# A change to a kernel

A Trainium2 kernel in raw Bass. Each change is traced through the code before it is run; then its result is given, and at the end why.

## The inputs

From the reference program:

~~~python
kernel_name = 'mk_macaron_d1_jaxref_r4_90f700'
~~~

The reference program's inputs, by name, type and shape:

~~~text
L0_attn_hidden: float32 [4, 1024, 256]
L0_attn_norm1_w: float32 [256]
L0_attn_norm2_w: float32 [256]
L0_attn_g_wq: float32 [256, 256]
L0_attn_g_kv_down: float32 [256, 64]
L0_attn_g_k_up: float32 [64, 64]
L0_attn_g_v_up: float32 [64, 64]
L0_attn_g_wo: float32 [256, 256]
L0_attn_l_wq: float32 [256, 256]
L0_attn_l_wk: float32 [256, 64]
L0_attn_l_wv: float32 [256, 64]
L0_attn_l_wo: float32 [256, 256]
L0_ffn_sim_matrix: float32 [256, 8]
L0_ffn_gates: float32 [8]
L0_ffn_q_proj: float32 [8, 256, 128]
L0_ffn_k_proj: float32 [8, 256, 128]
L0_ffn_v_proj: float32 [8, 256, 128]
L0_ffn_o_proj: float32 [8, 128, 256]
~~~

## The kernel

This version passes the check below. Parts that the changes do not touch are left out, as marked.

~~~python
import concourse.bass as bass
from concourse import mybir
from contextlib import ExitStack
P = 128
B, S, C = 4, 1024, 256
TILES = S // P
CT = C // P
HALF = 512
E, D = 8, 128
H, KVH, HD = 16, 4, 16
LAT = 64
WIN = 64
QK = (H + KVH) * HD
QKV = QK + KVH * HD
GW = LAT + H * HD
LW = QKV
AW = GW + LW + 2 * C
SPAN = P + WIN
XM = 4
PR = 6
STORE = 2
LAG = 2
MASKED = -30000.0
K_ID, K_NEG, K_WIN, K_TRI8, K_COS = 0, 128, 256, 256 + SPAN, 256 + SPAN + 64
K_TRI = K_COS + 4 * 64
K_ALL = K_TRI + 128
F32, F16, F32R, I32 = mybir.dt.float32, mybir.dt.float16, mybir.dt.float32r, mybir.dt.int32
ALU, ACT, AX = mybir.AluOpType, mybir.ActivationFunctionType, mybir.AxisListType
class Mem:
    def __init__(self, nc, ctx):
        def sb(name, shape, dt=F32):
            return ctx.enter_context(nc.sbuf_tensor(name, shape, dt))
        self.const = sb("const", [P, K_ALL])
# ... lines 34 to 39 left out
        self.o_hi = sb("o_hi", [P, E * C], F32R)
        self.o_lo = sb("o_lo", [P, E * C], F32R)
# ... lines 42 to 46 left out
        self.sig = sb("sig", [P, E])
        self.norm_w = sb("norm_w", [P, 2, CT])
        self.xa = sb("xa", [P, TILES, C])
        self.xb = sb("xb", [P, TILES, C])
        self.xn = sb("xn", [P, TILES, C])
# ... lines 52 to 54 left out
        self.stats = sb("stats", [P, TILES, 6])
        self.mv = sb("mv", [P, TILES, 2])
# ... lines 57 to 62 left out
        self.ps = ctx.enter_context(nc.psum_tensor("ps", [P, 8, HALF], F32))
    def at(self, name, word, n, dt=F32):
        words = n // 2 if dt == F16 else n
        assert (word + words) * 4 <= self.arena_bytes, (name, word + words)
        self.views += 1
        return self.nc.alloc_sbuf_tensor_at(f"{name}_{self.views}", [P, n], dt, offset=self.base + 4 * word, align_bytes=4)[:]
    def carve(self, *parts):
        word, views = 0, {}
        for name, n, dt in parts:
            views[name] = self.at(name, word, n, dt)
            word += n // 2 if dt == F16 else n
        return views
class Chain:
    def __init__(self, eng, sem):
        self.eng, self.sem, self.n = eng, sem, 0
    def done(self, ins):
        self.n += 1
        ins.then_inc(self.sem, 1)
    def wait(self):
        self.eng.wait_ge(self.sem, self.n)
    def link(self, ins):
        self.done(ins)
        self.wait()
def semaphores(nc, ctx, stage, names):
    return {name: ctx.enter_context(nc.semaphore(f"{stage}_{name}")) for name in names.split()}
def rsqrt(nc, chain, out, t, x):
    chain.link(nc.vector.tensor_scalar(t.bitcast(I32), x.bitcast(I32), 1, None, ALU.logical_shift_right))
    chain.link(nc.vector.tensor_scalar(out.bitcast(I32), t.bitcast(I32), -1.0, float(0x5F3759DF), ALU.mult, ALU.add))
    for _ in range(3):
        chain.link(nc.vector.scalar_tensor_tensor(t, out, -0.5, out, ALU.mult, ALU.mult))
        chain.link(nc.vector.tensor_tensor(t, t, x, ALU.mult))
        last = nc.vector.scalar_tensor_tensor(out, t, 1.5, out, ALU.add, ALU.mult)
        chain.link(last)
SETUP_SEMS = "x const w0 w1 w2 oo aw misc cast stage hi chain pchain pre sq exp"
def setup(nc, m, q, stored, ins):
    v = m.carve(("wst", 3 * E * CT * D, F32), ("ost", E * C, F32), ("ast", CT * AW, F32),
                ("sim", CT * E, F32), ("sq", CT * E, F32), ("ones", P, F32), ("gt", E, F32), ("rn", E, F32), ("rt", E, F32))
    wst = v["wst"].rearrange("p (w k d) -> p w k d", w=3, d=D)
    ast = v["ast"].rearrange("p (t n) -> p t n", t=CT)
    sim = v["sim"].rearrange("p (t e) -> p t e", t=CT)
    sq = v["sq"].rearrange("p (t e) -> p t e", t=CT)
    ones, gt, rn, rt = v["ones"], v["gt"], v["rn"], v["rt"]
    norm_ps = m.ps[:, 0, 0:E]
    with nc.Block() as block:
# ... lines 107 to 112 stand in the diff
            sp.dma_start(m.norm_w[:, 1, :], ins["L0_attn_norm2_w"].rearrange("(t p) -> p t", p=P),
                         allow_slow_non_contiguous=True).then_inc(q["misc"], 16)
            sp.dma_start(gt, ins["L0_ffn_gates"].partition_broadcast(P)).then_inc(q["misc"], 16)
            for i, n in enumerate(("q", "k", "v")):
# ... lines 117 to 123 stand in the diff
        def _(pool):
            chain = Chain(pool, q["pchain"])
            chain.done(nc.gpsimd.memset(m.zeros16[:], 0.0))
            nc.gpsimd.memset(ones, 1.0).then_inc(q["pre"], 1)
            pool.wait_ge(q["hi"], 4)
            nc.gpsimd.tensor_tensor(m.o_lo[:], v["ost"], m.o_hi[:].bitcast(F32), ALU.subtract)
# ... lines 130 to 137 left out
        def _(act):
            at = 0
            for name, n in (("L0_attn_g_kv_down", LAT), ("L0_attn_g_wq", C), ("L0_attn_l_wq", C), ("L0_attn_l_wk", KVH * HD),
                            ("L0_attn_l_wv", KVH * HD), ("L0_attn_g_wo", C), ("L0_attn_l_wo", C)):
                act.dma_start(ast[:, :, at:at + n], ins[name].rearrange("(t p) n -> p t n", p=P)).then_inc(q["aw"], 16)
                at += n
            act.dma_start(m.kv_up[:, 0:KVH * HD], ins["L0_attn_g_k_up"]).then_inc(q["aw"], 16)
            act.dma_start(m.kv_up[:, KVH * HD:], ins["L0_attn_g_v_up"]).then_inc(q["aw"], 16)
# ... lines 146 to 155 left out
        def _(dve):
            chain = Chain(dve, q["chain"])
            dve.wait_ge(q["misc"], 64)
            nc.vector.tensor_tensor(sq, sim, sim, ALU.mult).then_inc(q["sq"], 1)
            dve.wait_ge(q["const"], 16)
            nc.vector.tensor_copy(m.ident16[:], m.const[:, K_ID:K_ID + P])
            for j in range(2):
                nc.vector.tensor_scalar(m.win16[:, j, :], m.const[:, K_WIN:K_WIN + SPAN], -MASKED, MASKED, ALU.mult, ALU.add)
            nc.vector.tensor_scalar(m.tri16[:], m.const[:, K_TRI:K_TRI + P], -MASKED, MASKED, ALU.mult, ALU.add)
            dve.wait_ge(q["exp"], 1)
            chain.link(nc.vector.tensor_scalar(gt, gt, 1.0, None, ALU.add))
            chain.link(nc.vector.reciprocal(m.sig[:], gt))
            dve.wait_ge(q["stage"], 1)
            chain.link(nc.vector.tensor_scalar(gt, norm_ps, 1e-24, None, ALU.max))
            rsqrt(nc, chain, rn, rt, gt)
# ... lines 171 to 176 stand in the diff
            dve.wait_ge(q["aw"], 16 * 9)
            for t in range(CT):
                for i, (a, n) in enumerate(((0, GW), (GW, LW))):
                    nc.vector.tensor_scalar(ast[:, t, a:a + n], ast[:, t, a:a + n], m.norm_w[:, i, t:t + 1], None,
                                            ALU.mult).then_inc(q["cast"], 1)
            dve.wait_ge(q["hi"], 3)
            nc.vector.tensor_tensor(m.w_lo[:, 2], wst[:, 2], m.w_hi[:, 2].bitcast(F32), ALU.subtract)
            dve.wait_ge(q["hi"], 5)
            nc.vector.tensor_tensor(m.a_lo[:], ast, m.a_hi[:].bitcast(F32), ALU.subtract)
def clear(nc, q):
    ids = [s.num for s in q.values()]
    assert max(ids) - min(ids) == len(ids) - 1
    nc.gpsimd.sem_clear(range(min(ids), max(ids) + 1))
# ... lines 190 to 203 stand in the diff
        done(nc.vector.tensor_scalar(out[:, t, :], x[:, t, :], m.mv[:, t, 0:1], rstd[:, t:t + 1],
                                     ALU.subtract, ALU.mult))
def normed_mean_square(nc, m, chain, out):
    rstd = m.small[:, 1, :]
    chain.link(nc.vector.tensor_tensor(out, m.mv[:, :, 1], rstd, ALU.mult))
    chain.link(nc.vector.tensor_tensor(out, out, rstd, ALU.mult))
def transpose_rows(nc, m, pe, src, h, ct, bank):
    for t in range(4):
        ins = nc.tensor.transpose(m.ps[:, bank, t * P:t * P + P], src[:, 4 * h + t, ct * P:ct * P + P],
                                  m.const[:, K_ID:K_ID + P])
    return ins
def three_pass(nc, out, w_hi, w_lo, x_hi, x_lo, first, last):
    nc.tensor.matmul(out, w_hi, x_hi, start=first, stop=False)
    nc.tensor.matmul(out, w_lo, x_hi, start=False, stop=False)
    return nc.tensor.matmul(out, w_hi, x_lo, start=False, stop=last)
def load_rows(sp, m, sem, x_dram, b):
    for h in range(2):
        sp.dma_start(m.xa[:, 4 * h:4 * h + 4, :],
                     x_dram[bass.ds(b, 1), h * HALF:(h + 1) * HALF, :].rearrange("b (t p) c -> p (b t) c", p=P)).then_inc(sem, 16)
def ffn(nc, m, q, stored, b, x_dram, out_dram, first):
    x, out = (m.xa, m.xb) if first else (m.xb, m.xb)
    v = m.carve(("xmh", XM * CT * HALF, F32R), ("xml", XM * CT * HALF, F32R), ("qt", S, F32), ("kt", S, F32),
                ("vt", HALF, F32), ("v", TILES * D, F32), ("p", 2 * S, F32), ("at_hi", S, F32R), ("at_lo", S, F32R),
                ("m16", TILES * E, F16), ("lg", TILES * E, F32), ("gated", TILES * E, F32), ("mask", TILES * E, F32),
# ... lines 228 to 234 stand in the diff
    vv = v["v"].rearrange("p (t d) -> p t d", t=TILES)
    pp = v["p"].rearrange("p (r n) -> p r n", r=2)
    te = lambda n: v[n].rearrange("p (t e) -> p t e", t=TILES)
    m16, lg, gated, mask, w, w2 = (te(n) for n in ("m16", "lg", "gated", "mask", "w", "w2"))
    qt, kt, vt, at_hi, at_lo, cnt, rsum, nmax, rinv = (v[n] for n in
        ("qt", "kt", "vt", "at_hi", "at_lo", "cnt", "rsum", "nmax", "rinv"))
    lg_t = v["p"][0:E, 0:S]
# ... lines 242 to 248 stand in the diff
    EARLY = 0
    AB = [7, 4]
    score_bank = lambda i: [7, 1][i % 2] if i < 4 else [4, 6][i % 2]
    probs_bank = lambda n: 0 if n < 4 else n % 2
    OB = [1, 0] * (2 * EARLY) + [2, 3] * (8 - 2 * EARLY) + [2, 3, 5, 6] * 4
# ... lines 254 to 256 left out
    before = [sum(len(chunks(j)) for j in range(i)) for i in range(TILES + 1)]
# ... lines 258 to 264 left out
            if name[0] in work:
                work[name[0]](int(name[1]))
    def add_scaled(engine, eng, chain, j):
        part = scaled[:, j % 2]
        eng.wait_ge(q["y"], 4 * j + 4)
        chain.link(engine.tensor_tensor(part[:, 0:2, :], part[:, 0:2, :], part[:, 2:4, :], ALU.add))
        chain.link(engine.tensor_tensor(part[:, 0, :], part[:, 0, :], part[:, 1, :], ALU.add))
        eng.wait_ge(q["z"], 4 * j + 4)
        engine.tensor_tensor(out[:, j, :], out[:, j, :], part[:, 0, :], ALU.add).then_inc(q["res"], 1)
    with nc.Block() as block:
        @block.sync
        def _(sp):
            if not first:
                load_rows(sp, m, q["x"], x_dram, (b + 1) % B)
                for i in range(0, TILES, STORE):
                    sp.wait_ge(q["res"], i + STORE)
                    sp.dma_start(out_dram[bass.ds(b, 1), i * P:(i + STORE) * P, :].rearrange("b (t p) c -> p (b t) c", p=P),
                                 out[:, i:i + STORE, :]).then_inc(stored, 16)
                sp.wait_ge(q["x"], 32)
        @block.vector
        def _(dve):
            chain = Chain(dve, q["chain"])
            layernorm(nc, m, chain, x, m.xn, lambda ins: ins.then_inc(q["xln"], 1))
            normed_mean_square(nc, m, chain, ss)
            chain.link(nc.vector.tensor_scalar(ss, ss, float(C), 1e-24, ALU.mult, ALU.max))
            rsqrt(nc, chain, rn, m.small[:, 4, :], ss)
            for n in range(4):
                h, ct = divmod(n, 2)
                r = slice(h * HALF, (h + 1) * HALF)
# ... lines 294 to 331 stand in the diff
                dve.wait_ge(q["mb"], n + 1)
                if n >= XM:
                    dve.wait_ge(q["qkv"], n - XM + 1)
                mb = ps[:, MB[n % 2], :].unsqueeze(1).to_broadcast([P, CT, HALF])
                for o, i in ((xmh, m.xt_hi), (xml, m.xt_lo)):
                    nc.vector.tensor_tensor(o[:, n % XM], i[:, :, r].bitcast(F32), mb, ALU.mult).then_inc(q["xm"], 1)
            def row_max(i):
# ... lines 339 to 341 left out
                chain.link(nc.vector.tensor_tensor(dg, dg, m.const[:, K_NEG:K_NEG + P], ALU.add))
                nc.vector.tensor_reduce(nmax[:, i:i + 1], sc[:, 0:(i + 1) * P], AX.X, ALU.max, negate=True).then_inc(q["nm"], 1)
# ... lines 344 to 349 left out
            def attended_low(h):
                dve.wait_ge(q["ath"], h + 1)
                r = slice(h * HALF, (h + 1) * HALF)
                nc.vector.tensor_tensor(at_lo[:, r], ps[:, AB[h], :], at_hi[:, r].bitcast(F32), ALU.subtract).then_inc(q["atl"], 1)
            def add_outputs(j):
                dve.wait_ge(q["exp"], j + 1)
                if first and j == 0:
                    dve.wait_ge(stored, 16 * TILES // STORE)
                chain.link(nc.vector.reciprocal(rinv[:, j:j + 1], rsum[:, j:j + 1]))
                nc.vector.tensor_scalar(w2[:, j, :], w[:, j, :], rinv[:, j:j + 1], None, ALU.mult).then_inc(q["w2"], 1)
                dve.wait_ge(q["w2"], j + 1)
                for n, e in enumerate((0, 1, 4, 5)):
                    z = 4 * j + e // 2
                    if n % 2 == 0:
                        dve.wait_ge(q["zz"], z + 1)
                    src = x if e == 0 else out
# ... lines 366 to 383 stand in the diff
            for j in range(TILES - 1):
                add_scaled(nc.gpsimd, pool, chain, j)
        @block.scalar
        def _(act):
            for n in range(4):
                h, ct = divmod(n, 2)
                act.wait_ge(q["tr"], n + 1)
                nc.scalar.copy(m.xt_hi[:, ct, h * HALF:(h + 1) * HALF], ps[:, XB[n], :]).then_inc(q["hi"], 1)
# ... lines 392 to 398 stand in the diff
                act.wait_ge(q["qkv"], E * (h + 1))
                if h:
                    act.wait_ge(q["vt"], 1)
                nc.scalar.activation(qt[:, r], ps[:, QB[0], :], ACT.Copy, scale=float(D) ** -0.5).then_inc(q["ev"], 1)
                nc.scalar.copy(kt[:, r], ps[:, QB[1], :]).then_inc(q["ev"], 1)
# ... lines 404 to 407 left out
            def exponentials(i):
# ... lines 409 to 411 left out
                nc.scalar.activation(pp[:, i % 2, 0:(i + 1) * P], scores_of(i)[:, 0:(i + 1) * P], ACT.Exp, bias=nmax[:, i:i + 1],
                                     accum_out=rsum[:, i:i + 1]).then_inc(q["exp"], 1)
            def attended_high(h):
                act.wait_ge(q["pv"], h + 1)
                nc.scalar.copy(at_hi[:, h * HALF:(h + 1) * HALF], ps[:, AB[h], :]).then_inc(q["ath"], 1)
            def scale_outputs(j):
                act.wait_ge(q["w2"], j + 1)
                if j >= 2:
                    act.wait_ge(q["res"], j - 1)
                for e in (2, 3, 6, 7):
                    z = 4 * j + e // 2
                    if e % 2 == 0:
                        act.wait_ge(q["zz"], z + 1)
                    nc.scalar.activation(scaled[:, j % 2, e // 4 * 2 + e % 2, :], ps[:, OB[z], (e % 2) * C:(e % 2 + 1) * C], ACT.Copy,
                                         scale=w2[:, j, e:e + 1]).then_inc(q["y"], 1)
# ... lines 427 to 433 left out
        def _(pe):
# ... lines 435 to 437 left out
                transpose_rows(nc, m, pe, m.xn, h, ct, XB[n]).then_inc(q["tr"], 1)
            for h in range(2):
                pe.wait_ge(q["lo"], 2 * h + 2)
                for ct in range(CT):
                    r = slice(h * HALF, (h + 1) * HALF)
# ... lines 443 to 455 stand in the diff
                    last = nc.tensor.matmul(ps[:, MB[n % 2], t * P:(t + 1) * P], m16[:, 4 * h + t, e:e + 1].to_broadcast([P, P]),
                                            m.ident16[:], start=True, stop=True)
                last.then_inc(q["mb"], 1)
            def project(n):
# ... lines 460 to 463 left out
                for i in range(3):
                    for ct in range(CT):
                        last = three_pass(nc, ps[:, QB[i], :], m.w_hi[:, i, e * CT + ct], m.w_lo[:, i, e * CT + ct],
                                          xmh[:, n % XM, ct], xml[:, n % XM, ct], e == 0 and ct == 0, e == E - 1 and ct == CT - 1)
                last.then_inc(q["qkv"], 1)
            def values(h):
                pe.wait_ge(q["ev"], 3 * h + 3)
                for t in range(4):
                    last = nc.tensor.transpose(ps[:, VB[h], t * P:(t + 1) * P], vt[:, t * P:(t + 1) * P], m.const[:, K_ID:K_ID + P])
                last.then_inc(q["vt"], 1)
            def scores(i):
# ... lines 475 to 480 left out
                for a in range(0, n, HALF):
                    z = min(n, a + HALF)
                    last = nc.tensor.matmul(ps[:, score_bank(i) + a // HALF, 0:z - a], qt[:, i * P:(i + 1) * P], kt[:, a:z],
                                            start=True, stop=True)
                last.then_inc(q["s"], 1)
            def turn_probs(j):
# ... lines 487 to 492 left out
                for c, (k0, k1) in enumerate(chunks(j)):
# ... lines 494 to 496 left out
                    for k in range(k0, k1):
                        last = nc.tensor.transpose(ps[:, probs_bank(n), (k - k0) * P:(k - k0 + 1) * P],
                                                   pp[:, j % 2, k * P:(k + 1) * P], m.const[:, K_ID:K_ID + P])
                    last.then_inc(q["ptc"], 1)
            def attend(h):
# ... lines 502 to 505 left out
                for k in range(keys):
                    q0 = max(0, k - 4 * h) * P
                    last = nc.tensor.matmul(ps[:, AB[h], q0:HALF], vv[:, k, :], pt[h][:, k, q0:HALF], start=k == 0, stop=k == keys - 1)
                last.then_inc(q["pv"], 1)
            def outputs(j):
# ... lines 511 to 513 left out
                for ep in range(4):
                    z = 4 * j + ep
                    if OB[z] in OB[:z]:
                        last_use = z - 1 - OB[:z][::-1].index(OB[z])
                        pe.wait_ge(q["z" if last_use % 2 == 0 else "y"], 2 * (last_use // 2 + 1))
# ... lines 519 to 525 stand in the diff
                    mask_rows(n + 1)
                project(n)
                if n >= E:
                    run(work, early[n - E])
            run(work, late)
ATT_SEMS = ("chain pchain u ss rs tr hi lo lat latc pj qkv sqd rsq rsp qn khi hl va xb qkt qkc s e "
            "at att an tr2 hi2 lo2 o r used")
def attention(nc, m, q, local):
# ... lines 534 to 538 left out
    U = m.xa
# ... lines 540 to 549 left out
    pr = [v[name][:, i * 2 * HALF:(i + 1) * 2 * HALF].rearrange("p (j n) -> p j n", j=2) for name, i in place]
# ... lines 551 to 553 left out
    lat_t = m.at("lat", qt_word, S)[0:LAT, :]
    row_junk = m.at("junk", qt_word, TILES * C).rearrange("p (t c) -> p t c", t=TILES)
    at = [m.at_xt_lo[:, i, HALF:] for i in range(2)]
    ms, ss, rs, guess8 = (m.small[:, i, :] for i in (6, 2, 3, 4))
    rc = m.rc[:].rearrange("p (t h) -> p t h", t=4)
    ps, ps16 = m.ps, m.ps[:].bitcast(F16)
    cos = m.const[:, K_COS + 128 * local:K_COS + 128 * local + 64].rearrange("p (t f) -> p t f", t=TILES)
    sin = m.const[:, K_COS + 128 * local + 64:K_COS + 128 * local + 128].rearrange("p (t f) -> p t f", t=TILES)
    def rotary(h):
        r, shape = slice(HP * h, HP * h + HP), [P, HP, HS, HD // 2]
        pair = qkv[:, r, 0:QK].rearrange("p t (h f z) -> p t h f z", h=HS, z=2)
        to = rot[:, r, :].rearrange("p t (h f z) -> p t h f z", h=HS, z=2)
        cb, sb_ = (x[:, r, :].unsqueeze(2).to_broadcast(shape) for x in (cos, sin))
        return pair[:, :, :, :, 0], pair[:, :, :, :, 1], to, cb, sb_
    wo = GW + LW + (C if local else 0)
    XB, JB, LB = [0, 1, 6, 7], [2, 3], [4, 5]
    QKB = [6, 4, 5, 7, 0, 1] + 6 * [7]
# ... lines 571 to 577 left out
    SB, VB, AB = [0, 2], [4, 5], 6
    OB = [7, 7, 0, 1]
    steps, unit_end = [], []
    per = 1 if local else 2
    for h in range(2):
        for g in range(KVH):
            for k in range(4 * h + 4):
                a0, a1 = max(k * P, h * HALF), (h + 1) * HALF
                if local:
# ... lines 587 to 594 left out
    for i, n in enumerate(range(0, len(steps) + LAG * per, per)):
# ... lines 596 to 600 left out
        if n >= LAG * per:
            done = n - LAG * per + per
            plan.append(("p", done - per))
# ... lines 604 to 606 left out
            pending = [u for u, end in enumerate(unit_end) if end == done]
# ... lines 608 to 615 left out
    with nc.Block() as block:
        @block.gpsimd
        def _(pool):
            chain = Chain(pool, q["pchain"])
            chain.link(nc.gpsimd.memset(va, 0.0))
            chain.link(nc.gpsimd.memset(va[:, :, :, HD:HD + 1], 1.0))
            for h in range(2):
                r = slice(HP * h, HP * h + HP)
                pool.wait_ge(q["qkv"], HP * h + HP)
                even, odd, to, cb, sb_ = rotary(h)
                p1, p2 = (m.xn[:, i, :].rearrange("p t c -> p (t c)")[:, 0:HP * QK // 2].rearrange("p (t h f) -> p t h f", t=HP, h=HS)
                          for i in (slice(0, 4), slice(4, 8)))
                if h:
                    pool.wait_ge(q["rsp"], h)
                chain.done(nc.gpsimd.tensor_tensor(p1, even, sb_, ALU.mult))
                chain.link(nc.gpsimd.tensor_tensor(p2, odd, cb, ALU.mult))
                nc.gpsimd.tensor_tensor(to[:, :, :, :, 1], p1, p2, ALU.add).then_inc(q["rsp"], 1)
                nc.gpsimd.tensor_copy(va[:, r, :, 0:HD], qkv[:, r, QK:].rearrange("p t (g d) -> p t g d", d=HD)).then_inc(q["va"], 1)
            if local:
                for h in range(2):
                    r = slice(HP * h, HP * h + HP)
                    nc.gpsimd.tensor_tensor(m.xb[:, r, :], m.xb[:, r, :], U[:, r, :], ALU.add).then_inc(q["xb"], 1)
# ... lines 638 to 658 stand in the diff
                dve.wait_ge(q["qkv"], HP * h + HP)
                if h:
                    dve.wait_ge(q["rsq"], h)
                chain.done(nc.vector.tensor_tensor(t1, even, cb, ALU.mult))
                chain.link(nc.vector.tensor_tensor(t2, odd, sb_, ALU.mult))
                nc.vector.tensor_tensor(to[:, :, :, :, 0], t1, t2, ALU.subtract).then_inc(q["rsq"], 1)
            sums, guess, norms = (v[n_] for n_ in ("sums", "guess", "norms"))
            def head_sums(h):
                dve.wait_ge(q["sqd"], h + 1)
                chain.link(nc.vector.tensor_reduce(sums, squares[h].rearrange("p (n d) -> p n d", d=HD), AX.X, ALU.add))
            def head_norms(h):
                chain.link(nc.vector.tensor_scalar(sums, sums, 1.0 / HD, 1e-6, ALU.mult, ALU.add))
                rsqrt(nc, chain, norms, guess, sums)
# ... lines 672 to 674 left out
                for o, h0, hn in ((kn, H, KVH), (qn, 0, H)):
                    nc.vector.tensor_tensor(o.rearrange("p (t h) d -> p t h d", t=HP),
                                            rot[:, HP * h:HP * h + HP, h0 * HD:(h0 + hn) * HD].rearrange("p t (h d) -> p t h d", d=HD),
                                            nv[:, :, h0:h0 + hn].unsqueeze(3).to_broadcast([P, HP, hn, HD]), ALU.mult).then_inc(q["qn"], 1)
            def two_parts(h):
                dve.wait_ge(q["qn"], 2 * (h + 1))
                if h:
                    dve.wait_ge(q["qkt"], 6)
                    for z in range(2):
                        chain.done(nc.vector.tensor_copy(ke[:, :, z, 0:2, :], kn.unsqueeze(2).to_broadcast([P, HP * KVH, 2, HD])))
                else:
                    dve.wait_ge(q["khi"], 2)
                chain.link(nc.vector.tensor_copy(qe[:, :, 0::2, :], qn.unsqueeze(2).to_broadcast([P, HP * H, 2, HD])))
                for z in range(2):
                    nc.vector.tensor_tensor(ke[:, :, z, 2:4, :], kn.unsqueeze(2).to_broadcast([P, HP * KVH, 2, HD]),
                                            ke[:, :, z, 0:2, :], ALU.subtract).then_inc(q["hl"], 1)
                nc.vector.tensor_tensor(qe[:, :, 1::2, :], qn.unsqueeze(2).to_broadcast([P, HP * H, 2, HD]), qe[:, :, 0::2, :],
                                        ALU.subtract).then_inc(q["hl"], 1)
# ... lines 693 to 705 left out
            def unit_out(u):
# ... lines 707 to 709 left out
                nc.vector.tensor_copy(at[u % 2], ps[:, VB[u % 2], :]).then_inc(q["at"], 1)
            def unit_norm(u):
# ... lines 712 to 715 left out
                nc.vector.tensor_tensor(m.xn[:, 4 * h:4 * h + 4, g * 64:(g + 1) * 64].rearrange("p t (h d) -> p t h d", d=HD),
                                        a[:, :, :, 0:HD], rc.unsqueeze(3).to_broadcast([P, 4, 4, HD]), ALU.mult).then_inc(q["an"], 1)
            def take_rows(n):
                dve.wait_ge(q["tr2"], n + 1)
                r = slice(0, HALF)
                nc.vector.tensor_copy(m.xt_hi[:, n, r], ps[:, OB[0], :]).then_inc(q["hi2"], 1)
                dve.wait_ge(q["hi2"], n + 1)
                nc.vector.tensor_tensor(m.xt_lo[:, n, r], ps[:, OB[0], :], m.xt_hi[:, n, r].bitcast(F32), ALU.subtract).then_inc(q["lo2"], 1)
            def add_outputs(j):
                dve.wait_ge(q["o"], j + 1)
                both = slice(2 * j, 2 * j + 2)
                if local:
                    dve.wait_ge(q["xb"], j // 2 + 1)
# ... lines 729 to 734 stand in the diff
                nc.vector.tensor_tensor(m.xt_lo[:, ct, HALF:], ps[:, VB[ct], :], m.xt_hi[:, ct, HALF:].bitcast(F32),
                                        ALU.subtract).then_inc(q["lo2"], 1)
            for j in (2, 3):
                add_outputs(j)
        @block.scalar
        def _(act):
            def take_row_half(n):
                h, ct = divmod(n, 2)
# ... lines 743 to 754 stand in the diff
            act.wait_ge(q["rs"], 1)
            for h in range(2):
                if not local:
                    act.wait_ge(q["lat"], h + 1)
                    nc.scalar.copy(lat_t[:, h * HALF:(h + 1) * HALF], ps[0:LAT, LB[h], :]).then_inc(q["latc"], 1)
                for t in range(HP * h, HP * h + HP):
                    act.wait_ge(q["pj"], t + 1)
                    nc.scalar.activation(qkv[:, t, :], ps[:, JB[t % 2], 0:QKV], ACT.Copy, scale=rs[:, t:t + 1]).then_inc(q["qkv"], 1)
                act.wait_ge(q["qkv"], HP * h + HP)
                nc.scalar.activation(squares[h].rearrange("p (t n) -> p t n", t=HP), qkv[:, HP * h:HP * h + HP, 0:QK],
                                     ACT.Square).then_inc(q["sqd"], 1)
            act.wait_ge(q["qn"], 1)
            for z in range(2):
                nc.scalar.copy(ke[:, :, z, 0:2, :], kn.unsqueeze(2).to_broadcast([P, HP * KVH, 2, HD])).then_inc(q["khi"], 1)
# ... lines 769 to 774 left out
            def exponentials(n0):
                for n in range(n0, min(n0 + per, len(steps))):
# ... lines 777 to 780 left out
                    w_ = 2 * w if local else w
# ... lines 782 to 784 left out
            for ct in range(2):
                act.wait_ge(q["tr2"], ct + 3)
                nc.scalar.copy(m.xt_hi[:, ct, HALF:], ps[:, VB[ct], :]).then_inc(q["hi2"], 1)
        @block.tensor
        def _(pe):
            for n in range(4):
                h, ct = divmod(n, 2)
                if not local:
                    pe.wait_ge(q["u"], 4 * h + 4)
                transpose_rows(nc, m, pe, U, h, ct, XB[n]).then_inc(q["tr"], 1)
            for h in range(2):
                pe.wait_ge(q["lo"], 2 * h + 2)
                if not local:
                    r = slice(h * HALF, (h + 1) * HALF)
                    for ct in range(CT):
                        last = three_pass(nc, ps[:, LB[h], :], m.a_hi[:, ct, 0:P], m.a_lo[:, ct, 0:P], m.xt_hi[:, ct, r],
                                          m.xt_lo[:, ct, r], ct == 0, ct == CT - 1)
                    last.then_inc(q["lat"], 1)
                for t in range(4 * h, 4 * h + 4):
                    r = slice(t * P, (t + 1) * P)
                    if t >= 2:
                        pe.wait_ge(q["qkv"], t - 1)
                    c0, n = (GW, QKV) if local else (LAT, H * HD)
                    for ct in range(CT):
                        last = three_pass(nc, ps[:, JB[t % 2], 0:n], m.xt_hi[:, ct, r], m.xt_lo[:, ct, r],
                                          m.a_hi[:, ct, c0:c0 + n], m.a_lo[:, ct, c0:c0 + n], ct == 0, ct == CT - 1)
                    if not local:
                        pe.wait_ge(q["latc"], h + 1)
                        last = nc.tensor.matmul(ps[:, JB[t % 2], n:QKV], lat_t[:, r], m.kv_up[:], start=True, stop=True)
                    last.then_inc(q["pj"], 1)
            def turn_piece(j):
# ... lines 816 to 819 left out
                if kind == "q":
                    for i in range(H // 2):
                        n = (t % HP) * H + 2 * i
                        src = qe[:, n:n + 2].rearrange("p h s d -> p (h s d)")
                        last = nc.tensor.transpose(ps16[:, QKB[j], i * P:(i + 1) * P], src, m.ident16[:])
                else:
                    for i in range(2 * KVH):
                        src = ke[:, (t % HP) * KVH + i].rearrange("p z s d -> p (z s d)")
                        last = nc.tensor.transpose(ps16[:, QKB[j], i * P:(i + 1) * P], src, m.ident16[:])
                last.then_inc(q["qkt"], 1)
# ... lines 830 to 832 left out
            def scores(n0):
                g, h, k, a, q0, w, d = steps[n0]
                pe.wait_ge(q["qkc"], 6 * (h + 1))
                keys = slice(k * P, (k + 1) * P)
                for n in range(n0, n0 + per):
# ... lines 838 to 841 left out
                    for i in range(2):
                        rows = slice(64 * i, 64 * i + 64)
                        if local:
                            nc.tensor.matmul(ps[:, banks[i], 0:2 * w], m.ident16[:], m.win16[:, :, d:d + w], start=True, stop=False)
                            for j in range(2):
                                last = nc.tensor.matmul(ps[:, banks[i], j * w:(j + 1) * w], kt[rows, g, keys],
                                                        qt[rows, 2 * g + j, q0:q0 + w], start=False, stop=j == 1)
                        else:
                            c = 0
                            if d == 0:
                                c = P
                                nc.tensor.matmul(ps[:, banks[i], 0:P], m.ident16[:], m.tri16[:], start=True, stop=False)
                                last = nc.tensor.matmul(ps[:, banks[i], 0:P], kt[rows, g, keys], qt[rows, 2 * g + a, q0:q0 + P],
                                                        start=False, stop=True)
                            if c < w:
                                last = nc.tensor.matmul(ps[:, banks[i], c:w], kt[rows, g, keys], qt[rows, 2 * g + a, q0 + c:q0 + w],
                                                        start=True, stop=True)
                    last.then_inc(q["s"], 1)
            def products(n0):
                g, h, k, a, q0, w, d = steps[n0]
                u = h * KVH + g
                first = n0 == (unit_end[u - 1] if u else 0)
                if first and h and g == 0:
                    pe.wait_ge(q["va"], 2)
                if first and u >= 2:
                    pe.wait_ge(q["at"], u - 1)
                if first and local:
                    nc.tensor.matmul(ps[:, VB[u % 2], :], m.zeros16[:], m.zeros16[:].unsqueeze(1).to_broadcast([P, 4, P]),
                                     start=True, stop=True)
                pe.wait_ge(q["e"], n0 + per)
                for hd in range(4):
                    pair, i = divmod(hd, 2)
                    o = ps[32 * hd:32 * hd + 32, VB[u % 2], q0 - h * HALF:q0 - h * HALF + w]
                    if local:
                        last = nc.tensor.matmul(o, va[:, k, g, :], pr[n0 % PR][:, i, pair * w:(pair + 1) * w],
                                                start=False, stop=True, skip_group_check=True)
                    else:
                        last = nc.tensor.matmul(o, va[:, k, g, :], pr[(n0 + pair) % PR][:, i, 0:w], start=k == 0, stop=k == 4 * h + 3)
                last.then_inc(q["used"], per)
            def turn(u):
                pe.wait_ge(q["at"], u + 1)
                if u:
                    pe.wait_ge(q["an"], u)
                for t in range(4):
                    last = nc.tensor.transpose(ps[:, AB, t * P:(t + 1) * P], at[u % 2][:, t * P:(t + 1) * P], m.const[:, K_ID:K_ID + P])
                last.then_inc(q["att"], 1)
# ... lines 888 to 892 left out
            def outputs(j):
# ... lines 894 to 897 left out
                for t in (2 * j, 2 * j + 1):
                    r = slice(t * P, (t + 1) * P)
                    for ct in range(CT):
                        last = three_pass(nc, ps[:, OB[j], (t % 2) * C:(t % 2 + 1) * C], m.xt_hi[:, ct, r], m.xt_lo[:, ct, r],
                                          m.a_hi[:, ct, wo:wo + C], m.a_lo[:, ct, wo:wo + C], ct == 0, ct == CT - 1)
                last.then_inc(q["o"], 1)
# ... lines 904 to 910 left out
def build(nc, ins, out):
    ctx = ExitStack()
    with ctx:
# ... lines 914 to 918 left out
        x = ins["L0_attn_hidden"]
        setup(nc, m, qs, stored, ins)
        with nc.Fori(0, B) as b:
            ffn(nc, m, qf, stored, b, x, out, True)
            clear(nc, dict(qf, **qo))
            for local in (False, True):
                attention(nc, m, qa, local)
# ... lines 926 to 928 left out
        with nc.Block() as block:
            @block.sync
            def _(sp):
                sp.wait_ge(stored, 16 * TILES // STORE)
_INS = ["L0_attn_hidden", "L0_attn_norm1_w", "L0_attn_norm2_w", "L0_attn_g_wq", "L0_attn_g_kv_down", "L0_attn_g_k_up",
        "L0_attn_g_v_up", "L0_attn_g_wo", "L0_attn_l_wq", "L0_attn_l_wk", "L0_attn_l_wv", "L0_attn_l_wo", "L0_ffn_sim_matrix",
        "L0_ffn_gates", "L0_ffn_q_proj", "L0_ffn_k_proj", "L0_ffn_v_proj", "L0_ffn_o_proj"]
def constants():
# ... lines 937 to 939 left out
    c[:, K_ID:K_ID + P] = i == j
# ... lines 941 to 945 left out
    c[:, K_TRI8:K_TRI8 + E * E] = (e[None, :] < e[:, None]).astype(np.float32).reshape(1, -1)
# ... lines 947 to 952 left out
def kernel(**inputs):
# ... lines 954 to 957 left out
    arrays, ins = {}, {}
    for name in _INS:
        a = np.ascontiguousarray(inputs[name])
        arrays[f"in_{name}"] = a
        ins[name] = nc.dram_tensor(f"in_{name}", a.shape, mybir.dt.from_np(a.dtype), kind="ExternalInput").ap()
    arrays["in_const"] = constants()
    ins["const"] = nc.dram_tensor("in_const", (P, K_ALL), F32, kind="ExternalInput").ap()
    out = nc.dram_tensor("out_dram", (B, S, C), F32, kind="ExternalOutput").ap()
# ... lines 966 to 968 left out
~~~

## The check

Each version is built for the chip and then run in the instruction-level simulator with its race detector on. The run must end, and the outputs must be finite and agree with the reference within bounds. A version can fail by a data race, a semaphore race, a deadlock, NaN or inf, wrong values, a read of memory that it has not written, or a refusal by the build. The simulator fills memory that was never written with NaN and refuses most reads of bytes that still belong to an earlier tile. The race detector takes semaphore waits and drains, with what follows from them, as order. Queue order serves between TensorE's matmuls and transposes, except in the row-tile case below; on another engine it does not order a compute instruction's write after an earlier compute instruction's read, whatever the distance. It also counts as data races, when nothing orders them, two engines on one PSUM bank and 32-partition quadrant, reads included; two matmuls from different row tiles of one tiling mode into one bank and quadrant; and two Pool instructions in which different Q7 cores both read or both write the same 16 partitions, the cores being counted from each operand's start partition. A wait on an engine's compute instruction covers its earlier compute instructions. Most reads of SBUF or PSUM bytes last written under another tensor's name are refused, padding included.

## Change 1, to the kernel above

~~~diff
--- before.py
+++ after.py
@@ -107,6 +107,7 @@
         @block.sync
         def _(sp):
             sp.dma_start(m.const[:], ins["const"]).then_inc(q["const"], 16)
+            load_rows(sp, m, q["x"], ins["L0_attn_hidden"], 0)
             sp.dma_start(sim, ins["L0_ffn_sim_matrix"].rearrange("(t p) e -> p t e", p=P)).then_inc(q["misc"], 16)
             sp.dma_start(m.norm_w[:, 0, :], ins["L0_attn_norm1_w"].rearrange("(t p) -> p t", p=P),
                          allow_slow_non_contiguous=True).then_inc(q["misc"], 16)
@@ -117,7 +118,6 @@
                 sp.dma_start(wst[:, i], ins[f"L0_ffn_{n}_proj"].rearrange("e (t p) d -> p (e t) d", p=P)).then_inc(q[f"w{i}"], 16)
             sp.dma_start(v["ost"].rearrange("p (e c) -> p e c", e=E),
                          ins["L0_ffn_o_proj"].rearrange("e d c -> d e c")).then_inc(q["oo"], 16)
-            load_rows(sp, m, q["x"], ins["L0_attn_hidden"], 0)
             sp.sem_inc(stored, 16 * TILES // STORE)
             sp.wait_ge(q["x"], 32)
         @block.gpsimd
@@ -171,6 +171,8 @@
             chain.link(nc.vector.tensor_tensor(sim, sim, rn.unsqueeze(1).to_broadcast([P, CT, E]), ALU.mult))
             chain.link(nc.vector.tensor_copy(m.sn_hi[:], sim))
             chain.done(nc.vector.tensor_tensor(m.sn_lo[:], sim, m.sn_hi[:].bitcast(F32), ALU.subtract))
+            dve.wait_ge(q["x"], 32)
+            row_statistics(nc, m, chain, m.xa, range(TILES))
             for i in range(2):
                 dve.wait_ge(q["hi"], i + 1)
                 nc.vector.tensor_tensor(m.w_lo[:, i], wst[:, i], m.w_hi[:, i].bitcast(F32), ALU.subtract)
@@ -190,14 +192,14 @@
     nc.all_engine_barrier()
 FFN_SEMS = ("x chain xln tr hi lo lt ltc lg m gmax gexp mb xm qkv ev vt v s nm exp ptc pte pv ath atl "
             "zz z w2 y pchain res")
+def row_statistics(nc, m, chain, x, tiles):
+    for t in tiles:
+        chain.done(nc.vector.bn_stats(m.stats[:, t, :], x[:, t, :]))
+    chain.wait()
+    for t in tiles:
+        chain.done(nc.vector.bn_aggr(m.mv[:, t, :], m.stats[:, t, :]))
 def layernorm(nc, m, chain, x, out, done):
     var, rstd, guess = (m.small[:, i, :] for i in (0, 1, 4))
-    for t in range(TILES):
-        chain.done(nc.vector.bn_stats(m.stats[:, t, :], x[:, t, :]))
-    chain.wait()
-    for t in range(TILES):
-        chain.done(nc.vector.bn_aggr(m.mv[:, t, :], m.stats[:, t, :]))
-    chain.wait()
     chain.link(nc.vector.tensor_scalar(var, m.mv[:, :, 1], 1e-5, None, ALU.add))
     rsqrt(nc, chain, rstd, guess, var)
     for t in range(TILES):
@@ -228,7 +230,6 @@
                 ("w", TILES * E, F32), ("w2", TILES * E, F32), ("cnt", TILES, F32), ("rsum", TILES, F32),
                 ("nmax", TILES, F32), ("rinv", TILES, F32), ("g", TILES * E * E, F32),
                 ("pt0", 4 * HALF, F32))
-    v["eq"] = m.at("eq", 0, TILES * E * E)
     xmh = v["xmh"].rearrange("p (r t n) -> p r t n", r=XM, t=CT)
     xml = v["xml"].rearrange("p (r t n) -> p r t n", r=XM, t=CT)
     pt = [v["pt0"].rearrange("p (k n) -> p k n", n=HALF), m.at("pt1", 0, TILES * HALF).rearrange("p (k n) -> p k n", n=HALF)]
@@ -242,7 +243,7 @@
     ps = m.ps
     ss, rn = m.small[:, 2, :], m.small[:, 3, :]
     XB = [0, 1, 4, 5]
-    LT, LG = [6, 7], 2
+    LT, LG = [6, 7], [2, 1]
     MB = [2, 3]
     QB = [4, 5, 6]
     VB = [0, 3]
@@ -294,38 +295,40 @@
                 dve.wait_ge(q["hi"], n + 1)
                 nc.vector.tensor_tensor(m.xt_lo[:, ct, r], ps[:, XB[n], :], m.xt_hi[:, ct, r].bitcast(F32),
                                         ALU.subtract).then_inc(q["lo"], 1)
-            dve.wait_ge(q["lg"], 1)
-            full = [P, TILES, E]
-            cube = [P, TILES, E, E]
-            chain.link(nc.vector.tensor_tensor(lg, ps[:, LG, 0:TILES * E].rearrange("p (t e) -> p t e", t=TILES),
-                                               rn.unsqueeze(2).to_broadcast(full), ALU.mult))
-            chain.link(nc.vector.tensor_tensor(lg, lg, m.sig[:].unsqueeze(1).to_broadcast(full), ALU.subtract))
-            chain.done(nc.vector.tensor_scalar(gated, lg, 0.0, None, ALU.max))
-            chain.done(nc.vector.tensor_scalar(mask, lg, 0.0, None, ALU.is_gt))
-            g = v["g"].rearrange("p (t e j) -> p t e j", t=TILES, e=E)
-            eq = v["eq"].rearrange("p (t e j) -> p t e j", t=TILES, e=E)
-            le, lj = lg.unsqueeze(3).to_broadcast(cube), lg.unsqueeze(2).to_broadcast(cube)
-            chain.done(nc.vector.tensor_tensor(g, lj, le, ALU.is_gt))
-            chain.link(nc.vector.tensor_tensor(eq, lj, le, ALU.is_equal))
-            lower = m.const[:, K_TRI8:K_TRI8 + 64].rearrange("p (e j) -> p e j", e=E).unsqueeze(1).to_broadcast(cube)
-            chain.link(nc.vector.tensor_tensor(eq, eq, lower, ALU.mult))
-            chain.link(nc.vector.tensor_tensor(g, g, eq, ALU.add))
-            chain.done(nc.vector.tensor_reduce(w2, g, AX.X, ALU.add))
-            chain.done(nc.vector.tensor_reduce(cnt, mask, AX.X, ALU.add))
-            chain.link(nc.vector.tensor_reduce(nmax, gated, AX.X, ALU.max))
-            chain.done(nc.vector.tensor_scalar(w2, w2, 2.0, None, ALU.is_lt))
-            chain.done(nc.vector.tensor_tensor(gated, gated, nmax.unsqueeze(2).to_broadcast(full), ALU.subtract))
-            chain.link(nc.vector.tensor_scalar(cnt, cnt, 0.0, None, ALU.is_equal))
-            chain.link(nc.vector.tensor_tensor(w2, w2, cnt.unsqueeze(2).to_broadcast(full), ALU.mult))
-            chain.link(nc.vector.tensor_tensor(mask, mask, w2, ALU.max))
-            nc.vector.tensor_copy(m16, mask).then_inc(q["m"], 1)
+            full, cube = [P, 4, E], [P, 4, E, E]
+            def route(h):
+                r = slice(4 * h, 4 * h + 4)
+                lgh, gh, mh, wh, ch, nh = lg[:, r], gated[:, r], mask[:, r], w2[:, r], cnt[:, r], nmax[:, r]
+                dve.wait_ge(q["lg"], h + 1)
+                chain.link(nc.vector.tensor_tensor(lgh, ps[:, LG[h], 0:4 * E].rearrange("p (t e) -> p t e", t=4),
+                                                   rn[:, r].unsqueeze(2).to_broadcast(full), ALU.mult))
+                chain.link(nc.vector.tensor_tensor(lgh, lgh, m.sig[:].unsqueeze(1).to_broadcast(full), ALU.subtract))
+                chain.done(nc.vector.tensor_scalar(gh, lgh, 0.0, None, ALU.max))
+                chain.done(nc.vector.tensor_scalar(mh, lgh, 0.0, None, ALU.is_gt))
+                g = v["g"].rearrange("p (t e j) -> p t e j", t=TILES, e=E)[:, 0:4]
+                eq = v["g"].rearrange("p (t e j) -> p t e j", t=TILES, e=E)[:, 4:8]
+                le, lj = lgh.unsqueeze(3).to_broadcast(cube), lgh.unsqueeze(2).to_broadcast(cube)
+                chain.done(nc.vector.tensor_tensor(g, lj, le, ALU.is_gt))
+                chain.link(nc.vector.tensor_tensor(eq, lj, le, ALU.is_equal))
+                lower = m.const[:, K_TRI8:K_TRI8 + 64].rearrange("p (e j) -> p e j", e=E).unsqueeze(1).to_broadcast(cube)
+                chain.link(nc.vector.tensor_tensor(eq, eq, lower, ALU.mult))
+                chain.link(nc.vector.tensor_tensor(g, g, eq, ALU.add))
+                chain.done(nc.vector.tensor_reduce(wh, g, AX.X, ALU.add))
+                chain.done(nc.vector.tensor_reduce(ch, mh, AX.X, ALU.add))
+                chain.link(nc.vector.tensor_reduce(nh, gh, AX.X, ALU.max))
+                chain.done(nc.vector.tensor_scalar(wh, wh, 2.0, None, ALU.is_lt))
+                chain.done(nc.vector.tensor_tensor(gh, gh, nh.unsqueeze(2).to_broadcast(full), ALU.subtract))
+                chain.link(nc.vector.tensor_scalar(ch, ch, 0.0, None, ALU.is_equal))
+                chain.link(nc.vector.tensor_tensor(wh, wh, ch.unsqueeze(2).to_broadcast(full), ALU.mult))
+                chain.link(nc.vector.tensor_tensor(mh, mh, wh, ALU.max))
+                nc.vector.tensor_copy(m16[:, r], mh).then_inc(q["m"], 1)
             def routing_weights():
                 dve.wait_ge(q["gexp"], 1)
                 chain.link(nc.vector.tensor_tensor(w, w, mask, ALU.mult))
                 chain.link(nc.vector.tensor_reduce(cnt, w, AX.X, ALU.add))
                 chain.link(nc.vector.reciprocal(cnt, cnt))
                 chain.link(nc.vector.tensor_scalar(cnt, cnt, 0.5, None, ALU.mult))
-                chain.link(nc.vector.tensor_tensor(w, w, cnt.unsqueeze(2).to_broadcast(full), ALU.mult))
+                chain.link(nc.vector.tensor_tensor(w, w, cnt.unsqueeze(2).to_broadcast([P, TILES, E]), ALU.mult))
             def masked(n):
                 h, e = divmod(n, E)
                 r = slice(h * HALF, (h + 1) * HALF)
@@ -366,18 +369,32 @@
                     nc.vector.scalar_tensor_tensor(out[:, j, :], ps[:, OB[z], (e % 2) * C:(e % 2 + 1) * C], w2[:, j, e:e + 1],
                                                    src[:, j, :], ALU.mult, ALU.add).then_inc(q["z"], 1)
                     dve.wait_ge(q["z"], 4 * j + n + 1)
+                if first and j >= 2:
+                    statistics(j - 2)
             def other_outputs(j):
                 add_scaled(nc.vector, dve, chain, j)
+            def statistics(j):
+                dve.wait_ge(q["res"], j + 1)
+                row_statistics(nc, m, chain, out, [j])
             work = {"s": row_max, "t": take_probs, "a": attended_low, "o": add_outputs, "O": other_outputs}
+            route(0)
             for n in range(E + 2):
                 masked(n)
-                if n == 2:
+                if n == 1:
+                    route(1)
+                if n == 3:
                     routing_weights()
             for e in range(E):
                 run(work, early[e])
                 if E + e + 2 < 2 * E:
                     masked(E + e + 2)
+                elif e == E - 1 and not first:
+                    dve.wait_ge(q["x"], 32)
+                    row_statistics(nc, m, chain, m.xa, range(TILES))
             run(work, late + " O7")
+            if first:
+                statistics(TILES - 2)
+                statistics(TILES - 1)
         @block.gpsimd
         def _(pool):
             chain = Chain(pool, q["pchain"])
@@ -392,7 +409,7 @@
             for h in range(2):
                 act.wait_ge(q["lt"], h + 1)
                 nc.scalar.copy(lg_t[:, h * HALF:(h + 1) * HALF], ps[0:E, LT[h], :]).then_inc(q["ltc"], 1)
-            act.wait_ge(q["m"], 1)
+            act.wait_ge(q["m"], 2)
             nc.scalar.activation(w, gated, ACT.Exp).then_inc(q["gexp"], 1)
             def projected(h):
                 r = slice(h * HALF, (h + 1) * HALF)
@@ -443,13 +460,16 @@
                     last = three_pass(nc, ps[0:E, LT[h], :], m.sn_hi[:, ct], m.sn_lo[:, ct], m.xt_hi[:, ct, r], m.xt_lo[:, ct, r],
                                       ct == 0, ct == CT - 1)
                 last.then_inc(q["lt"], 1)
-            for t in range(TILES):
-                if t % 4 == 0:
-                    pe.wait_ge(q["ltc"], t // 4 + 1)
-                last = nc.tensor.transpose(ps[:, LG, t * E:(t + 1) * E], lg_t[:, t * P:(t + 1) * P], m.const[0:E, K_ID:K_ID + E])
-            last.then_inc(q["lg"], 1)
+            for h in range(2):
+                pe.wait_ge(q["ltc"], h + 1)
+                for t in range(4):
+                    last = nc.tensor.transpose(ps[:, LG[h], t * E:(t + 1) * E], lg_t[:, h * HALF + t * P:h * HALF + (t + 1) * P],
+                                               m.const[0:E, K_ID:K_ID + E])
+                last.then_inc(q["lg"], 1)
             def mask_rows(n):
                 h, e = divmod(n, E)
+                if e == 0:
+                    pe.wait_ge(q["m"], h + 1)
                 if n >= 2:
                     pe.wait_ge(q["xm"], 2 * (n - 1))
                 for t in range(4):
@@ -519,7 +539,6 @@
                     r, c = slice(j * P, (j + 1) * P), slice(2 * ep * C, (2 * ep + 2) * C)
                     three_pass(nc, ps[:, OB[z], :], at_hi[:, r], at_lo[:, r], m.o_hi[:, c], m.o_lo[:, c], True, True).then_inc(q["zz"], 1)
             work = {"v": values, "s": scores, "t": turn_probs, "a": attend, "o": outputs}
-            pe.wait_ge(q["m"], 1)
             mask_rows(0)
             for n in range(2 * E):
                 if n + 1 < 2 * E:
@@ -638,21 +657,24 @@
         @block.vector
         def _(dve):
             chain = Chain(dve, q["chain"])
-            if local:
-                dve.wait_ge(q["ss"], TILES)
-                chain.link(nc.vector.tensor_scalar(ms, ss, 1.0 / C, 1e-6, ALU.mult, ALU.add))
-            else:
+            def row_scales():
+                rsqrt(nc, chain, rs, guess8, ms)
+                dve.sem_inc(q["rs"], 1)
+            if not local:
                 layernorm(nc, m, chain, m.xb, U, lambda ins: ins.then_inc(q["u"], 1))
                 normed_mean_square(nc, m, chain, ms)
                 chain.link(nc.vector.tensor_scalar(ms, ms, 1e-6, None, ALU.add))
-            rsqrt(nc, chain, rs, guess8, ms)
-            dve.sem_inc(q["rs"], 1)
+                row_scales()
             for n in range(4):
                 h, ct = divmod(n, 2)
                 r = slice(h * HALF, (h + 1) * HALF)
                 dve.wait_ge(q["hi"], n + 1)
                 nc.vector.tensor_tensor(m.xt_lo[:, ct, r], ps[:, XB[n], :], m.xt_hi[:, ct, r].bitcast(F32),
                                         ALU.subtract).then_inc(q["lo"], 1)
+            if local:
+                dve.wait_ge(q["ss"], TILES)
+                chain.link(nc.vector.tensor_scalar(ms, ss, 1.0 / C, 1e-6, ALU.mult, ALU.add))
+                row_scales()
             def rope(h):
                 even, odd, to, cb, sb_ = rotary(h)
                 t1, t2 = (rot_t[:, i * HP * QK // 2:(i + 1) * HP * QK // 2].rearrange("p (t h f) -> p t h f", t=HP, h=HS) for i in range(2))
@@ -729,6 +751,9 @@
                 to = m.xb if local else U
                 nc.vector.tensor_tensor(to[:, both, :], to[:, both, :], ps[:, OB[j], :].rearrange("p (t c) -> p t c", t=2),
                                         ALU.add).then_inc(q["r"], 1)
+                if local:
+                    dve.wait_ge(q["r"], j + 1)
+                    row_statistics(nc, m, chain, m.xb, (2 * j, 2 * j + 1))
             follow({"u": unit_out, "t": unit_norm, "w": two_parts, "q": take_piece, "x": take_rows, "o": add_outputs})
             for ct in range(2):
                 dve.wait_ge(q["hi2"], ct + 3)
@@ -743,12 +768,11 @@
                 act.wait_ge(q["tr"], n + 1)
                 nc.scalar.copy(m.xt_hi[:, ct, h * HALF:(h + 1) * HALF], ps[:, XB[n], :]).then_inc(q["hi"], 1)
             if local:
-                for t in range(TILES):
-                    nc.scalar.activation(row_junk[:, t, :], U[:, t, :], ACT.Square, accum_out=ss[:, t:t + 1]).then_inc(q["ss"], 1)
-                    if t % 4 == 3:
-                        take_row_half(t // 4)
-                for n in range(2, 4):
-                    take_row_half(n)
+                for h in range(2):
+                    for n in (2 * h, 2 * h + 1):
+                        take_row_half(n)
+                    for t in range(4 * h, 4 * h + 4):
+                        nc.scalar.activation(row_junk[:, t, :], U[:, t, :], ACT.Square, accum_out=ss[:, t:t + 1]).then_inc(q["ss"], 1)
             else:
                 for n in range(4):
                     take_row_half(n)
~~~

### Trace

1. Inventory, in diff order.
 - Setup SP: `load_rows` moves up the queue (`m.xa`, `q["x"]`).
 - Setup DVE: waits x>=32, then `row_statistics` into `m.stats` and `m.mv`.
 - `layernorm`: loses its statistics part and now reads `m.mv` left by an earlier stage.
 - `ffn` views: `v["eq"]` is gone, and eq is now the second half of `g`.
 - `LG`: becomes banks [2, 1].
 - Router: becomes `route(h)`, with m raised twice.
 - `ffn` DVE: adds `statistics(j)` on `q["res"]`; the second ffn adds statistics of `m.xa` on `q["x"]`.
 - `ffn` ACT waits m>=2. PE transposes per half, lg is raised twice, and the m wait moves into `mask_rows`.
 - Attention DVE: row scales move after the lo parts when local; `add_outputs` adds statistics of `m.xb`.
 - Attention ACT: the local squares are reordered.

2. Setup. Two DMAs add 16 each to x, so `dve.wait_ge(q["x"], 32)` covers all of `m.xa`. bn_stats 0..7 are counted, `chain.wait()` stands before bn_aggr, and the aggregates are counted but not waited for. Does the first `layernorm` read them unordered? It runs in a later stage; setup already ends with an unwaited write of `m.a_lo` that PE reads later, so the stage end must order it. The printed `nc.all_engine_barrier()` in `clear` is that kind of boundary.

3. Source of `m.mv` for each layernorm. First ffn, b=0: setup. First ffn, b>0: second ffn's `row_statistics(m.xa)`. Global attention: first ffn's `statistics` of `out` = `m.xb`. Second ffn: local `add_outputs`. Each input has a writer for all eight tiles: local j=0..3 gives tiles 0..7. In the first ffn, j=2..7 gives tiles 0..5, and the two tail calls give 6 and 7.

4. PSUM bank 2. DVE reads `LG[0]` in `route(0)`, and PE next writes it in `mask_rows(0)`, since MB[0]=2. That call starts with `pe.wait_ge(q["m"], h + 1)` = 1, raised by the last copy of `route(0)`. The wait covers the earlier DVE read.

5. PSUM bank 1. It was XB[1], and PE has passed lo>=4 before the logit transposes. DVE reads bank 1 in `route(1)`. The next PE writers are scores on bank 1, issued after `project(8)`. `mask_rows(8)` comes before `project(7)` and waits m>=2. Bank 1 is ordered.

6. Router buffers. `g` holds 8·64 = 512 words, so `[:, 0:4]` and `[:, 4:8]` are 256 words each. The writes of g and eq are linked before the multiply. The reduce of g in `route(0)` is covered by the link of the `nh` reduce, so `route(1)` may overwrite it. `m16`, `mask`, `gated` and `nmax` are split by tile. ACT reads the whole `gated` only at m>=2.

7. Could the router deadlock? DVE order is route(0), masked(0), masked(1), route(1). masked(1) needs mb>=2; PE gives mask_rows(0) at m=1 and mask_rows(1) with no xm wait, since n<2. lg=2 is raised before either. mask_rows(2) waits xm>=2, given by masked(0). masked(4) needs qkv>=1 from project(0), whose masked data exist. `routing_weights` at n=3 comes after route(1), so ACT can raise gexp. No cycle.

8. Second ffn statistics. The branch `elif e == E - 1 and not first` is reached at e=7, because 17<16 is false. It waits x>=32 from two DMAs of that stage. Older readers of `m.mv` are covered by many chain waits. Ordered.

9. Local attention. ACT raises hi four times around the squares, and DVE makes the four lo parts, then waits ss>=8. PE needs lo and not rs; ACT waits rs afterwards, having already issued every square. No cycle. In `add_outputs`, `dve.wait_ge(q["r"], j + 1)` follows DVE's own increment, and q["r"] counts j in order. The read of `m.xb` follows its write.

10. Now `q["res"]`. It is raised in `add_scaled`, on Pool for `j in range(TILES - 1)`, that is tiles 0..6, and on DVE for tile 7 through O7. Which increments meet `dve.wait_ge(q["res"], j + 1)` in `statistics(j)`?
 - j=0, called in add_outputs(2): res>=1, where only Pool can have incremented.
 - j=5, called in add_outputs(7): res>=6. DVE has not yet issued O7, so these are Pool 0..5.
 - j=6, called after `run(work, late + " O7")`: res>=7. DVE's own tile 7 increment has been issued already.

11. Can tile 7's increment arrive before Pool's tile 6? O7 waits y>=32 and z>=32. ACT's scale_outputs(7) waits only `q["res"]` >= 6, meaning Pool 0..5. The z increments are DVE's own. Tile 7 uses `scaled[:, 1]` and tile 6 uses `scaled[:, 0]`, so no buffer handover joins them. With Pool 0..5 done and DVE 7 done, res = 6+1 = 7, and `statistics(6)` proceeds while Pool may still be adding into `out[:, 6]`. The Trainium skill (architecture page) says engines run in parallel and are ordered through semaphores only, so nothing else holds Pool 6 before this read.

12. Was this ambiguity there before? The older waits on res are ACT's j-1, at most 6, and SP's 2, 4, 6, 8. Thresholds up to 6 are met before tile 7 can be scaled, since ACT's own wait at 6 precedes y=32; threshold 8 needs every increment. Threshold 7 is new, and the only one that two different sets of increments can meet. `statistics(7)` waits 8 and is sound, but it comes after the read in `statistics(6)`.

13. Weighing. Banks, router, statistics hand-over and wait cycles all close. The remaining fault is the wait res>=7 in the first ffn, which Pool's tile 6 or DVE's tile 7 can satisfy. The unordered read of `m.xb` tile 6 is its consequence, so a data race report is the runner-up. The forecast is that the detector names the semaphore race first.

Verdict before the run: it fails with a semaphore race (chance of passing: 7 in 100).

### Result

The version failed with a semaphore race.

~~~text
SemaphoreRace: DVE (I-651) waits for semaphore $180 ffn_res >= 7, which can be met by Pool (I-708) (incremented it to 7) and also by DVE (I-649) (incremented it to 8): on hardware the wait may pass after either.
~~~

## Trying a fix

Steps 10 to 12 found this fault: the wait `ffn_res >= 7` (I-651) is that of `statistics(TILES - 2)`. Pool's I-708 is the tile 6 increment, DVE's I-649 the tile 7 one. The tail must wait for all eight before either read.

~~~diff
--- before.py
+++ after.py
@@ -394,6 +394,6 @@
             run(work, late + " O7")
             if first:
-                statistics(TILES - 2)
-                statistics(TILES - 1)
+                dve.wait_ge(q["res"], TILES)
+                row_statistics(nc, m, chain, out, (TILES - 2, TILES - 1))
         @block.gpsimd
         def _(pool):
~~~

Threshold 8 needs Pool's seven increments and DVE's one, so no subset meets it, and both tail tiles are complete before `bn_stats` reads them. Pool's tile 6 needs only y and z counts already due, so the longer wait closes no cycle. Waits up to 6 precede tile 7's increment. Both tiles still get their statistics. The remaining risk is a second fault, perhaps in left-out lines, that the first report hid. Chance of passing: 88 in 100.

The patched version passed the check.

The run shows that the reported race is gone once the tail waits for all eight `res` increments, and that no second fault shows; the patched version was not run on a chip. It cures the fault and gives up only starting tile 6's statistics before DVE's tile 7 add ends. The forecast's "Waits up to 6 precede tile 7's increment" is false for SP: only the increments that each of its waits counts must precede it.

## Why change 1 failed

The rule is the one that the message states: a wait must not be satisfiable by different increments. Where every increment adds 1, as here, an increment outside the count is harmless only when it is ordered after the wait or after the counted increments. Before the change every `res` threshold was either protected by ACT's wait before it scales tile 7 or needed all increments.

A chip could be harmed too (not run): `bn_stats` could read tile 6 of `m.xb` before or during Pool's add and spoil the statistics that global attention's `layernorm` uses.

The trace in hindsight. Steps 10 to 12 decided it, and recounted, their numbers hold: y and z reach 32, ACT's last wait is 6, and `statistics(5)` waits for 6. Step 2 infers the order at the end of the stage from a neighbouring unwaited write, and step 8's "many chain waits" names no line. The patched version keeps those accesses and the new router and bank order, and it passes the check, which settles these doubts for the simulator only.

To carry over. When a change adds a wait or an increment on a counter that more than one engine or DMA increments, list for each exact threshold every subset of increments that can reach it. Neighbouring thresholds on the same counter may be safe while the new one is not.
